# A change to a kernel

A Trainium2 kernel in Tile for eight cores. Each change is traced through the code before it is run; then its result is given, and at the end why.

## The inputs

From the reference program:

~~~python
kernel_name = 'mk_seq_postln_d1_jaxref_r8_20e676'
_drawn_inputs = setup_float32
def setup_float32(seed: int=0):
    np.random.seed(seed)
    _w = jnp.asarray
    def _L0_attn_setup():
        import jax, jax.numpy as jnp
        import numpy as np
        N_HEAD = 32
        ROPE_BASE = 10000.0
        def _rope_cos_sin(T, n_elem, dtype):
            theta = 1.0 / ROPE_BASE ** (jnp.arange(0, n_elem, 2, dtype=dtype) / n_elem)
            seq_idx = jnp.arange(T, dtype=dtype)
            idx_theta = jnp.outer(seq_idx, theta)
            idx_theta2 = jnp.concatenate([idx_theta, idx_theta], axis=-1)
            return (jnp.cos(idx_theta2), jnp.sin(idx_theta2))
        def _apply_rope(x, cos, sin):
            d2 = x.shape[-1] // 2
            rot = jnp.concatenate([-x[..., d2:], x[..., :d2]], axis=-1)
            return x * cos + rot * sin
        key = jax.random.key(0)
        k1, k2, k3, k4 = jax.random.split(key, 4)
        B, T, C = (1, 256, 512)
        s_in = 1.0 / np.sqrt(C)
        return {'x': jax.random.normal(k1, (B, T, C), jnp.float32), 'w_attn': jax.random.normal(k2, (3 * C, C), jnp.float32) * s_in, 'w_proj': jax.random.normal(k3, (C, C), jnp.float32) * s_in, 'adapter_wte': jax.random.normal(k4, (10, C), jnp.float32), 'gating': jnp.ones((1,), jnp.float32)}
    _L0_attn_in = _L0_attn_setup()
    def _L0_ffn_setup():
        import jax, jax.numpy as jnp
        import numpy as np
        TOP_K = 2
        SCALING = 32.0 / 64.0
        key = jax.random.key(0)
        ks = jax.random.split(key, 6)
        Bsz, S, Din, Dout, R, E = (4, 256, 512, 512, 64, 16)
        x = jax.random.normal(ks[0], (Bsz, S, Din), dtype=jnp.float32)
        base_w = jax.random.normal(ks[1], (Dout, Din), dtype=jnp.float32) * 0.02
        base_b = jax.random.normal(ks[2], (Dout,), dtype=jnp.float32) * 0.02
        A = jax.random.normal(ks[3], (R, Din), dtype=jnp.float32) * (1.0 / np.sqrt(Din))
        B = jax.random.normal(ks[4], (E, Dout, R), dtype=jnp.float32) * 0.02
        router_w = jax.random.normal(ks[5], (E, Din), dtype=jnp.float32) * 0.02
        return {'x': x, 'base_w': base_w, 'base_b': base_b, 'A': A, 'B': B, 'router_w': router_w}
    _L0_ffn_in = _L0_ffn_setup()
    _d = {'L0_attn_x': _L0_attn_in['x'], 'L0_attn_w_attn': _L0_attn_in['w_attn'], 'L0_attn_w_proj': _L0_attn_in['w_proj'], 'L0_attn_adapter_wte': _L0_attn_in['adapter_wte'], 'L0_attn_gating': _L0_attn_in['gating'], 'L0_ffn_base_w': _L0_ffn_in['base_w'], 'L0_ffn_base_b': _L0_ffn_in['base_b'], 'L0_ffn_A': _L0_ffn_in['A'], 'L0_ffn_B': _L0_ffn_in['B'], 'L0_ffn_router_w': _L0_ffn_in['router_w']}
    _x0 = _d['L0_attn_x']
    _d['L0_attn_x'] = jax.random.normal(jax.random.fold_in(jax.random.key(0), 1), (2, 1024, 512), dtype=_x0.dtype)
    del _x0
    return _d
def setup_float32(seed=0):
    import zlib
    import numpy as np
    out = dict(_drawn_inputs(seed))
    spreads = {}
    factors = {'L0_ffn_base_b': 3.179}
    for name, (base, spread) in spreads.items():
        noise = np.random.default_rng([zlib.crc32(name.encode()), seed]).standard_normal(out[name].shape)
        drawn = base * np.exp(spread * noise) if base else spread * noise
        out[name] = jnp.asarray(drawn.astype(out[name].dtype))
    for name, factor in factors.items():
        out[name] = (out[name] * factor).astype(out[name].dtype)
    return out
def setup_inputs():
    return {k: jnp.asarray(v).astype(jnp.bfloat16) for k, v in setup_float32(0).items()}
~~~

## The kernel

This version passes the check below. Parts that the changes do not touch are left out, as marked.

~~~python
import numpy as np
import ml_dtypes
import concourse.bass as bass
from concourse import mybir
from concourse.libnrt import (
    PhysicalAddress,
    get_dma_mask_from_physical,
    logical_to_physical_core_id,
)
BF = mybir.dt.bfloat16
F32 = mybir.dt.float32
I32 = mybir.dt.int32
U32 = mybir.dt.uint32
AF = mybir.ActivationFunctionType
ALU = mybir.AluOpType
AX = mybir.AxisListType
ET = mybir.EngineType
GROUPS = [list(range(8))]
BLOCKS = [(0, 512), (512, 512)]
CHUNKS = [(0, 512, 0), (512, 384, 1), (896, 128, 1)]
LIMIT = 280.0 * 280.0
NEG = -1.0e30
WARM = 8
FILL = [(1, 2), (1, 1), (1, 1)]
def input_shard_spec():
    return {"L0_attn_x": ("core_a", None, None)}
def _np_bf(a):
    return np.ascontiguousarray(a).astype(ml_dtypes.bfloat16)
def _constants():
    eye = np.eye(128, dtype=np.float32)
    rot = np.zeros((128, 256), np.float32)
# ... lines 32 to 63 left out
    amask = np.zeros((128, 4), np.float32)
# ... lines 65 to 87 left out
    f[:, 3] = ((np.arange(128) % 32) == 17).astype(np.float32)
    f[:, 4:20] = np.arange(16)[None, :]
    f[:, 20] = f[:, 3] * NEG
    return _np_bf(early), _np_bf(late), _np_bf(tab), f
def kernel(tc, ins, outs):
    nc = tc.nc
    with tc.sbuf_pool(name="sb", bufs=1) as pool, tc.sbuf_pool(name="rot", bufs=2) as rot, tc.psum_pool(
        name="ps", bufs=1
    ) as pp:
        with tc.manual_schedule(engines={ET.PE, ET.Activation, ET.DVE, ET.Pool, ET.SP}):
            _body(tc, nc, ins, outs, pool, rot, pp)
class Fill:
    def __init__(self):
        self.q = []
        self.held = False
    def add(self, *gens):
        self.q.extend(gens)
    def step(self, n=1):
        while n > 0 and self.q:
            g = self.q[0]
            try:
                v = next(g)
                n -= 1
            except StopIteration:
                self.q.pop(0)
                continue
            if v == "r" and len(self.q) > 1:
                self.q[0], self.q[1] = self.q[1], self.q[0]
    def drain(self):
        while self.q:
            self.step()
def _body(tc, nc, ins, outs, pool, rot, pp):
    PE, ACT, DVE, PO, SP = nc.tensor, nc.scalar, nc.vector, nc.gpsimd, nc.sync
    c_early, c_late, c_tab, c_f = _constants()
    NE, NL = c_early.shape[1], c_late.shape[1]
# ... lines 123 to 126 left out
    d_mbig = nc.inline_tensor(
        _np_bf(np.where(np.arange(896)[None, :] - 384 > np.arange(128)[:, None], NEG, 0.0)), name="c_mbig"
    )
    x = ins["L0_attn_x"]
    w = ins["L0_attn_w_attn"]
    NC = len(CHUNKS)
    cst = pool.tile([128, NE], BF, name="cst")
    cl = pool.tile([128, NL], BF, name="cl")
    tab = pool.tile([128, 1024], BF, name="tab")
    mbig = pool.tile([128, 896], BF, name="mbig")
    cf = pool.tile([128, 21], F32, name="cf")
    xt = pool.tile([128, 8, 512], BF, name="xt")
    wn = pool.tile([128, 3, 512], BF, name="wn")
    wte = pool.tile([10, 512], BF, name="wte")
    gat = pool.tile([128, 1], BF, name="gat")
    xres = pool.tile([128, NC, 512], BF, name="xres")
    w2n = pool.tile([128, 4, 128], BF, name="w2n")
    bn = pool.tile([128, 4, 2, 64], BF, name="bn")
    arn = pool.tile([128, 512], BF, name="arn")
    rtn = pool.tile([16, 512], BF, name="rtn")
    biasb = pool.tile([128, 512], BF, name="biasb")
# ... lines 148 to 176 left out
    for ci, (c0, cn, _) in enumerate(CHUNKS):
        T = cn // 4
# ... lines 179 to 188 left out
    amask = cl[:, o : o + 4]; o += 4
# ... lines 190 to 194 left out
    eps = cf[:, 0:1]
    mcol = cf[:, 1:2]
    ocol = cf[:, 2:3]
    hcol = cf[:, 3:4]
    hbig = cf[:, 20:21]
    iota16 = cf[:, 4:20]
    warm = pool.tile([128, 1], F32, name="warm")
    wz = pool.tile([128, 512], BF, name="wz")
# ... lines 203 to 205 left out
    xT = pool.tile([128, 4, 1024], BF, name="xT")
    wqT = pool.tile([128, 4, 256], BF, name="wqT")
    wkT = pool.tile([128, 4, 256], BF, name="wkT")
    wvT = pool.tile([128, 4, 128], BF, name="wvT")
    qa = [pool.tile([128, 1024], BF, name=f"qa{g}") for g in range(2)]
    ka = [pool.tile([128, 1024], BF, name=f"ka{g}") for g in range(2)]
    kd = [pool.tile([128, 1024], BF, name=f"kd{g}") for g in range(2)]
    odiag = [pool.tile([128, 1024], BF, name=f"odiag{g}") for g in range(2)]
    for g in range(2):
        PO.memset(odiag[g][:], 0.0)
    vaug = pool.tile([128, 8, 8, 32], BF, name="vaug")
    PO.memset(vaug[:, :, :, 16:32], 1.0)
    nmax = pool.tile([128, 1], F32, name="nmax")
    PO.memset(nmax[:], 0.0)
    acol = pool.tile([128, 1], F32, name="acol")
    PO.memset(acol[:], 1.0)
    combp = pool.tile([128, 128], BF, name="combp")
    PO.memset(combp[:], 0.0)
    SP.dma_start(out=mbig[:], in_=d_mbig[:, :])
    SP.dma_start(out=biasb[:], in_=ins["L0_ffn_base_b"][:].partition_broadcast(128))
    wteT = pool.tile([128, 4, 8, 10], BF, name="wteT")
    akb = [pool.tile([128, 4, 10], BF, name=f"akb{g}") for g in range(2)]
    avb = pool.tile([80, 128], BF, name="avb")
    oa = pool.tile([128, 1024], BF, name="oa")
    wsh = pool.tile([128, 1024], BF, name="wsh")
    wall = pool.tile([128, 8, 1024], BF, name="wall")
    AT = pool.tile([128, 4, 128], BF, name="AT")
    RT = pool.tile([128, 4, 16], BF, name="RT")
    gbuf = [pool.tile([128, 8, 512], BF, name=f"gbuf{c}") for c in range(NC)]
    ysend = [pool.tile([128, 8, cn // 4], BF, name=f"ysend{c}") for c, (_, cn, _) in enumerate(CHUNKS)]
    yrecv = [pool.tile([128, 8, cn // 4], BF, name=f"yrecv{c}") for c, (_, cn, _) in enumerate(CHUNKS)]
    for gb in gbuf:
        PO.memset(gb[:], 0.0)
    wpT = lambda i: wall[:, i, 0:512]
    bwT = lambda i: wall[:, 4 + i, 0:512]
    BT = lambda p: wall[:, p, 512:1024]
    obank = pp.tile([128, 512], F32, name="obank")
    def mt(dtype=F32):
        return pp.tile([128, 512 if dtype == F32 else 1024], dtype, name="m", tag="m", bufs=1)
    def st(dtype=F32):
        return pp.tile([128, 1024 if dtype == F32 else 2048], dtype, name="s", tag="s", bufs=3)
    def warmup(n):
        t = mt()
        for _ in range(n):
            PE.matmul(t[:], lhsT=wz[:, 0:128], rhs=wz[:], start=True, stop=True)
    def prep_w():
        for s, dst in ((1, wkT), (0, wqT)):
            t = st()
            for kt in range(4):
                PE.matmul(t[:, kt * 256 : kt * 256 + 256], lhsT=wn[:, s, kt * 128 : kt * 128 + 128],
                          rhs=rotm, start=True, stop=True)
            DVE.tensor_copy(dst[:, 0:2, :].rearrange("p a b -> p (a b)"), t[:, 0:512])
            ACT.copy(dst[:, 2:4, :].rearrange("p a b -> p (a b)"), t[:, 512:1024])
    def prep_wv(al):
        t = al(BF)
        for kt in range(4):
            PE.transpose(t[:, kt * 128 : kt * 128 + 128], wn[:, 2, kt * 128 : kt * 128 + 128], ident)
        DVE.tensor_copy(wvT[:].rearrange("p a b -> p (a b)"), t[:, 0:512])
    def xtrans(bi, al, act):
        c0, cn = BLOCKS[bi]
        t0 = c0 // 128
        for half in range(2):
            t = al(BF)
            tt = t[:, 0:1024].rearrange("p (k i c) -> p k i c", k=4, i=2)
            for i in range(2):
                for kt in range(4):
                    PE.transpose(tt[:, kt, i, :], xt[:, t0 + 2 * half + i, kt * 128 : kt * 128 + 128], ident)
            dst = xT[:, :, c0 + 256 * half : c0 + 256 * half + 256]
            src = tt.rearrange("p k i c -> p k (i c)")
            if act == 2:
                ACT.copy(dst, src)
            elif act:
                ACT.copy(dst[:, 2:4], src[:, 2:4])
                DVE.tensor_copy(dst[:, 0:2], src[:, 0:2])
            else:
                DVE.tensor_copy(dst, src)
            yield
    flags = {}
    def proj_qk(bi, al, first):
        c0, cn = BLOCKS[bi]
        sq = [rot.tile([128, 512], BF, name=f"sq{i}") for i in range(4)]
        kc = [rot.tile([128, 512], BF, name=f"kc{g}") for g in range(2)]
        def raw(wT, dst, off, g, s):
            t = al()
            for kt in range(4):
                PE.matmul(t[:, 0:cn], lhsT=wT[:, kt, g * 128 : g * 128 + 128],
                          rhs=xT[:, kt, c0 : c0 + cn], start=kt == 0, stop=kt == 3)
                if kt == 1 and not first:
                    yield
            if first:
                ACT.activation(s[:, 0:cn], t[:, 0:cn], AF.Square)
            DVE.tensor_tensor(out=dst[:, off : off + cn], in0=t[:, 0:cn], in1=tab[:, c0 : c0 + cn], op=ALU.mult)
            yield
        def fold(g):
            t = al()
            PE.matmul(t[:, 0:cn], lhsT=dupsum, rhs=kc[g][:, 0:cn], start=True, stop=True)
            if first:
                ACT.copy(ka[g][:, c0 : c0 + cn], t[:, 0:cn])
                DVE.tensor_copy(kd[g][:, c0 : c0 + cn], t[:, 0:cn])
            else:
                DVE.tensor_copy(ka[g][:, c0 : c0 + cn], t[:, 0:cn])
                PO.tensor_copy(kd[g][:, c0 : c0 + cn], ka[g][:, c0 : c0 + cn])
                PO.tensor_tensor(out=sq[2 + g][:, 0:cn], in0=kc[g][:, 0:cn], in1=kc[g][:, 0:cn], op=ALU.mult)
                PO.tensor_tensor(out=sq[g][:, 0:cn], in0=qa[g][:, c0 : c0 + cn], in1=qa[g][:, c0 : c0 + cn], op=ALU.mult)
            yield
        for g in range(2):
            yield from raw(wkT, kc[g], 0, g, sq[2 + g])
        if first:
            yield from fold(0)
        yield from raw(wqT, qa[0], c0, 0, sq[0])
        if first:
            yield from fold(1)
        yield from raw(wqT, qa[1], c0, 1, sq[1])
        if not first:
            for g in range(2):
                yield from fold(g)
        if first:
            oq, ok = ones_k, ones_k
        else:
            oq, ok = ones_q, ones_q
        return sq, oq, ok
    def vproj(bi, al, act=False):
        c0, cn = BLOCKS[bi]
        t0, nt = c0 // 128, cn // 128
        t = al()
        for i in range(nt):
            for kt in range(4):
                PE.matmul(t[:, i * 128 : i * 128 + 128], lhsT=xT[:, kt, c0 + i * 128 : c0 + i * 128 + 128],
                          rhs=wvT[:, kt, :], start=kt == 0, stop=kt == 3)
            if i == 1:
                yield "h"
        (ACT.copy if act else DVE.tensor_copy)(vaug[:, t0 : t0 + nt, :, 0:16], t[:, 0:cn].rearrange("p (t h d) -> p t h d", t=nt, h=8))
        yield
    def bound(bi, al, sqs):
        sq, oq, ok = sqs
        c0, cn = BLOCKS[bi]
        DVE.memset(nmax[0:64, :], 0.0)
        t = al()
        for i in range(4):
            PE.matmul(t[32 * i : 32 * i + 32, 0:cn], lhsT=oq if i < 2 else ok, rhs=sq[i][:, 0:cn], start=True, stop=True)
        mx = rot.tile([128, 1], F32, name="mx")
        DVE.tensor_reduce(out=mx[:], in_=t[:, 0:cn], axis=AX.X, op=ALU.max)
        nb = rot.tile([128, 1], BF, name="nb")
        DVE.tensor_tensor(out=nb[:], in0=nmax[:], in1=mx[:], op=ALU.max)
        DVE.tensor_copy(nmax[:], nb[:])
        yield
        t = al(BF)
        PE.transpose(t[0:1, 0:128], nb[:], ident)
        m2 = rot.tile([1, 2], F32, name="m2")
        DVE.tensor_reduce(out=m2[:], in_=t[0:1, 0:128].rearrange("p (a b) -> p a b", a=2), axis=AX.X, op=ALU.max)
        flag = rot.tile([1, 1], I32, name="flag")
        DVE.tensor_scalar(out=flag[:], in0=m2[:, 0:1], scalar1=m2[:, 1:2], scalar2=LIMIT, op0=ALU.mult, op1=ALU.is_gt)
        if bi:
            DVE.tensor_tensor(out=flag[:], in0=flag[:], in1=flags[bi - 1][:], op=ALU.max)
        flags[bi] = flag
        yield
    def adapter_prep():
        t = mt(BF)
        for kt in range(4):
            PE.transpose(t[:, kt * 10 : kt * 10 + 10], wte[:, kt * 128 : kt * 128 + 128], ident[0:10, 0:10])
        DVE.tensor_copy(wteT[:], t[:, 0:40].rearrange("p (k a) -> p k a", k=4).unsqueeze(2).to_broadcast([128, 4, 8, 10]))
        gatf = pool.tile([128, 1], F32, name="gatf")
        DVE.tensor_copy(gatf[:], gat[:])
        yield
        t = mt()
        for g in range(2):
            for kt in range(4):
                PE.matmul(t[:, g * 10 : g * 10 + 10], lhsT=wkT[:, kt, g * 128 : g * 128 + 128],
                          rhs=wteT[:, kt, 0, :], start=kt == 0, stop=kt == 3)
        akt = pool.tile([128, 20], BF, name="akt")
        DVE.tensor_copy(akt[:], t[:, 0:20])
        yield
        t = mt()
        for kt in range(4):
            PE.matmul(t[0:80, 0:128], lhsT=wteT[:, kt, :, :].rearrange("p a b -> p (a b)"), rhs=wvT[:, kt, :],
                      start=kt == 0, stop=kt == 3)
        DVE.scalar_tensor_tensor(out=avb[:], in0=t[0:80, 0:128], scalar=gatf[0:80, :], in1=vmask[0:80, :],
                                 op0=ALU.mult, op1=ALU.mult)
        yield
        t = mt()
        PE.matmul(t[:, 0:20], lhsT=duptop, rhs=akt[:], start=True, stop=True)
        for g in range(2):
            DVE.scalar_tensor_tensor(out=akb[g][:], in0=t[:, g * 10 : g * 10 + 10].unsqueeze(1).to_broadcast([128, 4, 10]),
                                     scalar=acol[:], in1=amask.unsqueeze(2).to_broadcast([128, 4, 10]),
                                     op0=ALU.mult, op1=ALU.mult)
        yield
    def adapter_block(bi):
        c0, cn = BLOCKS[bi]
        t0, nt = c0 // 128, cn // 128
        t = mt()
        pa = rot.tile([128, 4, 8, 10], F32, name="pa")
        mx = rot.tile([128, 4, 8], F32, name="amx")
        for i in range(nt):
            for g in range(2):
                PE.matmul(t[:, i * 80 + g * 40 : i * 80 + g * 40 + 40],
                          lhsT=qa[g][:, c0 + i * 128 : c0 + i * 128 + 128],
                          rhs=akb[g][:].rearrange("p a b -> p (a b)"), start=True, stop=True)
        v = t[:, 0 : nt * 80].rearrange("p (t h k) -> p t h k", t=nt, h=8)
        DVE.tensor_reduce(out=mx[:, 0:nt], in_=v, axis=AX.X, op=ALU.max)
        DVE.tensor_tensor(out=pa[:, 0:nt], in0=v, in1=mx[:, 0:nt].unsqueeze(3).to_broadcast([128, nt, 8, 10]), op=ALU.subtract)
        yield
        pe_ = rot.tile([128, 4, 8, 10], BF, name="pe_")
        ACT.activation(pe_[:, 0:nt].rearrange("p t h k -> p (t h k)"), pa[:, 0:nt].rearrange("p t h k -> p (t h k)"),
                       AF.Exp, scale=1.0 / float(np.sqrt(512.0)))
        yield
        sm = rot.tile([128, 4, 8], F32, name="asm")
        DVE.tensor_reduce(out=sm[:, 0:nt], in_=pe_[:, 0:nt], axis=AX.X, op=ALU.add)
        DVE.reciprocal(sm[:, 0:nt], sm[:, 0:nt])
        pn = rot.tile([128, 4, 8, 10], BF, name="pn")
        DVE.tensor_tensor(out=pn[:, 0:nt], in0=pe_[:, 0:nt], in1=sm[:, 0:nt].unsqueeze(3).to_broadcast([128, nt, 8, 10]), op=ALU.mult)
        yield
        t = mt(BF)
        for i in range(nt):
            PE.transpose(t[0:80, i * 128 : i * 128 + 128], pn[:, i].rearrange("p h k -> p (h k)"), ident)
        paT = rot.tile([80, 512], BF, name="paT")
        DVE.tensor_copy(paT[:, 0:cn], t[0:80, 0:cn])
        yield
        t = mt()
        PE.matmul(t[:, 0:cn], lhsT=avb[:], rhs=paT[:, 0:cn], start=True, stop=True)
        DVE.tensor_copy(oa[:, c0 : c0 + cn], t[:, 0:cn])
        yield
    def wprep():
        t = mt(BF)
        for ot in range(4):
            PE.transpose(t[:, ot * 128 : ot * 128 + 128], w2n[:, ot, :], ident)
            PE.transpose(t[:, 512 + ot * 128 : 512 + ot * 128 + 128], bn[:, ot].rearrange("p e r -> p (e r)"), ident)
        DVE.tensor_copy(wsh[:], t[:])
        with tc.collective(replica_groups=GROUPS, shared_outs=[wall[:]], sems=1, alternate_barrier_sems=True) as cc:
            (r,) = cc.sems
            inc = cc.remote_dma_broadcast_einops(wall[:], wsh[:], remote_sem=r, repeat="R p f -> S p R f")
            cc.wait_inc(r, inc, acquire=[wall[:]])
        yield
        t = mt(BF)
        for it in range(4):
            PE.transpose(t[:, it * 128 : it * 128 + 128], arn[:, it * 128 : it * 128 + 128], ident)
        for it in range(4):
            PE.transpose(t[:, 512 + it * 16 : 512 + it * 16 + 16], rtn[:, it * 128 : it * 128 + 128], ident[0:16, 0:16])
        DVE.tensor_copy(AT[:].rearrange("p a b -> p (a b)"), t[:, 0:512])
        DVE.tensor_copy(RT[:].rearrange("p a b -> p (a b)"), t[:, 512:576])
        yield
    def guard(bi):
        c0, cn = BLOCKS[bi]
        t0, nt = c0 // 128, cn // 128
        rv = nc.values_load(flags[bi][0:1, 0:1], skip_runtime_bounds_check_because="the flag is 0 or 1")
        with tc.If(rv > 0):
            DVE.tensor_copy(acol[:], mcol)
            for g in range(2):
                t = st()
                PE.matmul(t[:, 0:cn], lhsT=sumonly, rhs=qa[g][:, c0 : c0 + cn], start=True, stop=True)
                DVE.tensor_scalar(out=qa[g][:, c0 : c0 + cn], in0=t[:, 0:cn], scalar1=hcol, scalar2=None, op0=ALU.add)
                DVE.tensor_scalar(out=ka[g][:, 0 : c0 + cn], in0=ka[g][:, 0 : c0 + cn], scalar1=mcol, scalar2=ocol,
                                  op0=ALU.mult, op1=ALU.add)
                DVE.tensor_scalar(out=kd[g][:, c0 : c0 + cn], in0=kd[g][:, c0 : c0 + cn], scalar1=0.0, scalar2=hbig,
                                  op0=ALU.mult, op1=ALU.add)
            with tc.For_i(0, nt, 1) as i:
                off = i * 128 + c0
                qi = rot.tile([128, 2, 128], BF, name="g_qi", bufs=1)
                ki = rot.tile([128, 2, 128], BF, name="g_ki", bufs=1)
                qh = rot.tile([128, 2, 4, 128], BF, name="g_qh", bufs=1)
                vi = rot.tile([128, 8, 32], BF, name="g_vi", bufs=1)
                mi = rot.tile([128, 512], BF, name="g_mi", bufs=1)
                mp = rot.tile([128, 2, 4, 32], BF, name="g_mp", bufs=1)
                mq = rot.tile([128, 1], F32, name="g_mq", bufs=1)
                am = amask.unsqueeze(2).to_broadcast([128, 4, 128])
                for g in range(2):
                    DVE.tensor_copy(qi[:, g, :], qa[g][:, bass.ds(off, 128)])
                    DVE.tensor_copy(ki[:, g, :], ka[g][:, bass.ds(off, 128)])
                    DVE.tensor_tensor(out=qh[:, g], in0=qi[:, g, :].unsqueeze(1).to_broadcast([128, 4, 128]), in1=am, op=ALU.mult)
                DVE.tensor_copy(vi[:], vaug[:, bass.ds(i + t0, 1), :, :].rearrange("p a h d -> p (a h) d"))
                DVE.tensor_copy(mi[:], mbig[:, bass.ds(384 - i * 128, 512)])
# ... lines 476 to 486 left out
                for g in range(2):
# ... lines 488 to 497 left out
                    pd = rot.tile([128, 4, 128], BF, name="g_pd", bufs=1)
                    ACT.activation(pd[:].rearrange("p a b -> p (a b)"), t[:, 0:512], AF.Exp, scale=0.25)
                    t = st()
                    for j in range(4):
                        PE.matmul(t[:, j * 128 : j * 128 + 128], lhsT=vi[:, 4 * g : 4 * g + 4, :].rearrange("p a b -> p (a b)"),
                                  rhs=pd[:, j, :], start=True, stop=True)
                    for j in range(4):
                        DVE.tensor_copy(odiag[g][32 * j : 32 * j + 32, bass.ds(off, 128)],
                                        t[32 * j : 32 * j + 32, j * 128 : j * 128 + 128])
    def units(ci):
        c0, cn, _ = CHUNKS[ci]
        t0, nt = c0 // 128, cn // 128
        segs = [(kt, 0, cn) for kt in range(t0)] + [(t0 + i, i * 128, cn - i * 128) for i in range(nt)]
        out, cur, used = [], [], 0
        for kt, q0, n in segs:
            while n:
                diag = kt >= t0 and q0 == (kt - t0) * 128
                m = min(128 if diag else n, 512 - used)
                cur.append((kt, q0, m, used, diag))
                q0, n, used = q0 + m, n - m, used + m
                if used == 512:
                    out.append((512, cur))
                    cur, used = [], 0
        if cur:
            out.append((used, cur))
        return out
    osb = {}
    pend = []
    def s_unit(ci, g, b):
        c0 = CHUNKS[ci][0]
        S = [st(), st()]
        nseg = len(b[1])
        for i, (kt, q0, n, col, diag) in enumerate(b[1]):
            lk = kd if diag else ka
            for hh in range(2):
                for pr in range(2):
                    j = 2 * pr + hh
                    PE.matmul(S[pr][:, hh * 512 + col : hh * 512 + col + n],
                              lhsT=lk[g][32 * j : 32 * j + 32, kt * 128 : kt * 128 + 128],
                              rhs=qa[g][32 * j : 32 * j + 32, c0 + q0 : c0 + q0 + n],
                              start=i == 0, stop=i == nseg - 1, tile_position=(32 * j, 0))
        P = [rot.tile([128, 2, 512], BF, name=f"P{pr}", bufs=4) for pr in range(2)]
        for pr in range(2):
            ACT.activation(P[pr][:, :, 0 : b[0]], S[pr][:].rearrange("p (a b) -> p a b", a=2)[:, :, 0 : b[0]],
                           AF.Exp, scale=0.25)
            for kt, q0, n, col, diag in b[1]:
                if diag:
                    v = P[pr][:, :, col : col + 128]
                    PO.affine_select(out=v, in_=v, pattern=[[0, 2], [1, 128]], base=0, channel_multiplier=-1,
                                     compare_op=ALU.is_ge, fill=0.0)
        return P
    def pv_unit(ci, g, b, P, first, last):
        cn = CHUNKS[ci][1]
        ns = len(b[1])
        for si, (kt, q0, n, col, diag) in enumerate(b[1]):
            for j in range(4):
                PE.matmul(obank[32 * j : 32 * j + 32, q0 : q0 + n], lhsT=vaug[:, kt, 4 * g + j, :],
                          rhs=P[j // 2][:, j % 2, col : col + n], start=first and si == 0, stop=last and si == ns - 1,
                          tile_position=(0, 32 * j))
        if last:
            ob = rot.tile([128, 512], BF, name=f"ob{g}")
            c0 = CHUNKS[ci][0]
            DVE.tensor_tensor(out=ob[:, 0:cn], in0=obank[:, 0:cn], in1=odiag[g][:, c0 : c0 + cn], op=ALU.add)
            osb[ci, g] = ob
    def attention(ci, fill, na, nb, flush=False):
        bl = units(ci)
        for g in range(2):
            for bi, b in enumerate(bl):
                P = s_unit(ci, g, b)
                while len(pend) > 1:
                    pv_unit(*pend.pop(0))
                    if pend[0][4]:
                        break
                fill(na)
                pend.append((ci, g, b, P, bi == 0, bi == len(bl) - 1))
                fill(nb)
        if flush:
            while pend:
                pv_unit(*pend.pop(0))
    def normalize(ci, al):
        c0, cn, _ = CHUNKS[ci]
        T = cn // 4
        nt = cn // 128
        tl = al()
        for i in range(nt):
            for g in range(2):
                PE.matmul(tl[:, i * 8 : i * 8 + 8], lhsT=osb[ci, g][:, i * 128 : i * 128 + 128], rhs=lsel[g],
                          start=g == 0, stop=g == 1)
        rl = rot.tile([128, 4, 8], F32, name="rl")
        DVE.reciprocal(rl[:, 0:nt].rearrange("p a b -> p (a b)"), tl[:, 0 : nt * 8])
        rx = rot.tile([128, 4, 8, 16], BF, name="rx")
        DVE.tensor_copy(rx[:, 0:nt], rl[:, 0:nt].unsqueeze(3).to_broadcast([128, nt, 8, 16]))
        yield
        tv = al()
        for g in range(2):
            PE.matmul(tv[:, 0:cn], lhsT=selv[g], rhs=osb[ci, g][:, 0:cn], start=g == 0, stop=g == 1)
        yv = rot.tile([128, 512], BF, name="yv")
        (ACT.copy if ci == NC - 1 else DVE.tensor_copy)(yv[:, 0:cn], tv[:, 0:cn])
        yield
        tr = al()
        for i in range(nt):
            PE.matmul(tr[:, i * 128 : i * 128 + 128], lhsT=rx[:, i].rearrange("p a b -> p (a b)"), rhs=ident,
                      start=True, stop=True)
        DVE.tensor_tensor(out=yv[:, 0:cn], in0=tr[:, 0:cn], in1=yv[:, 0:cn], op=ALU.mult)
        for half in range(2):
            DVE.tensor_tensor(out=ysend[ci][:, 4 * half : 4 * half + 4, :].rearrange("p a b -> p (a b)"),
                              in0=yv[:, 0:cn], in1=oa[:, c0 : c0 + cn], op=ALU.add)
        with tc.collective(replica_groups=GROUPS, shared_outs=[yrecv[ci][:]], sems=1, alternate_barrier_sems=True) as cc:
            (r,) = cc.sems
            inc = cc.remote_dma_broadcast_einops(yrecv[ci][:], ysend[ci][:].rearrange("p a b -> p (a b)"), remote_sem=r,
                                                 rearrange="R p (S t) -> S p R t")
            cc.wait_inc(r, inc, acquire=[yrecv[ci][:]])
        for _ in range(4 if ci < NC - 1 else 1):
            yield
    def layernorm(t, T, out, pre):
        st_ = rot.tile([128, 1, 6], F32, name=pre + "st")
        DVE.bn_stats(out=st_[:T, 0, :], in_=t)
        mv = rot.tile([128, 2], F32, name=pre + "mv")
        DVE.bn_aggr(out=mv[:T], in_=st_[:T])
        rs = rot.tile([128, 1], F32, name=pre + "rs")
        ACT.activation(rs[:T], mv[:T, 1:2], AF.Ln, bias=eps[:T])
        ACT.activation(rs[:T], rs[:T], AF.Exp, scale=-0.5)
        DVE.tensor_scalar(out=out, in0=t, scalar1=mv[:T, 0:1], scalar2=rs[:T], op0=ALU.subtract, op1=ALU.mult)
    def tail(ci, al):
        c0, cn, _ = CHUNKS[ci]
        T = cn // 4
        ys = rot.tile([128, 4, 128], BF, name="ys")
        bsel = (pid_s // 4) * 4
        DVE.tensor_copy(ys[:, :, 0:T], yrecv[ci][:, bass.ds(bsel, 4), :])
        t = al()
        PE.matmul(t[:T, 0:512], lhsT=ident[0:T, 0:T], rhs=xres[:T, ci, :], start=True, stop=False)
        for i in range(4):
            PE.matmul(t[:T, 0:512], lhsT=ys[:, i, 0:T], rhs=wpT(i), start=False, stop=i == 3)
            if i == 1:
                yield
        x1 = rot.tile([128, 512], BF, name="x1")
        layernorm(t[:T, 0:512], T, x1[:T], "a")
        yield
        yield
        t = al(BF)
        for i in range(4):
            PE.transpose(t[:, i * T : i * T + T], x1[:T, i * 128 : i * 128 + 128], ident[0:T, 0:T])
        x1T = rot.tile([128, 4, 128], BF, name="x1T")
        DVE.tensor_copy(x1T[:, :, 0:T], t[:, 0 : 4 * T].rearrange("p (a b) -> p a b", a=4))
        yield
        t = al()
        for i in range(4):
            PE.matmul(t[:T, 0:16], lhsT=x1T[:, i, 0:T], rhs=RT[:, i, :], start=i == 0, stop=i == 3)
        for i in range(4):
            PE.matmul(t[:, 128 : 128 + T], lhsT=AT[:, i, :], rhs=x1T[:, i, 0:T], start=i == 0, stop=i == 3)
        lo = rot.tile([128, 16], F32, name="lo")
        DVE.tensor_copy(lo[:T], t[:T, 0:16])
        m8 = rot.tile([128, 8], F32, name="m8")
        DVE.max(out=m8[:T], in_=lo[:T])
        nm = rot.tile([128, 1], F32, name="nm")
        DVE.tensor_scalar(out=nm[:T], in0=m8[:T, 0:1], scalar1=-1.0, scalar2=None, op0=ALU.mult)
        ex = rot.tile([128, 16], F32, name="ex")
        zz = rot.tile([128, 1], F32, name="zz")
        ACT.activation(ex[:T], lo[:T], AF.Exp, bias=nm[:T], accum_out=zz[:T])
        h2 = rot.tile([128, 128], BF, name="h2")
        DVE.tensor_copy(h2[:, 0:T], t[:, 128 : 128 + T])
        i8 = rot.tile([128, 8], U32, name="i8")
        DVE.max_index(out=i8[:T], in_max=m8[:T], in_values=lo[:T])
        i2 = rot.tile([128, 2], F32, name="i2")
        DVE.tensor_copy(i2[:T], i8[:T, 0:2])
        mk = rot.tile([128, 16], F32, name="mk")
        DVE.tensor_scalar(out=mk[:T], in0=iota16[:T], scalar1=i2[:T, 0:1], scalar2=None, op0=ALU.is_equal)
        DVE.scalar_tensor_tensor(out=mk[:T], in0=iota16[:T], scalar=i2[:T, 1:2], in1=mk[:T], op0=ALU.is_equal, op1=ALU.add)
        s12 = rot.tile([128, 1], F32, name="s12")
        DVE.scalar_tensor_tensor(out=ex[:T], in0=ex[:T], scalar=1.0, in1=mk[:T], op0=ALU.mult, op1=ALU.mult,
                                 accum_out=s12[:T])
        DVE.tensor_scalar(out=zz[:T], in0=zz[:T], scalar1=1e-6, scalar2=s12[:T], op0=ALU.mult, op1=ALU.add)
        DVE.reciprocal(zz[:T], zz[:T])
        DVE.tensor_scalar(out=combp[:T, 0:16], in0=ex[:T], scalar1=zz[:T], scalar2=0.5, op0=ALU.mult, op1=ALU.mult)
        x1b = rot.tile([128, 512], BF, name="x1b")
        PO.tensor_tensor(out=x1b[:T], in0=x1[:T], in1=biasb[:T], op=ALU.add)
        mm = [(x1T[:, i, 0:T], bwT(i)) for i in range(4)] + [(ident[0:T, 0:T], x1b[:T, :])]
        tz = None
        if ci == NC - 1:
            tz = al()
            for i, (l, r) in enumerate(mm):
                PE.matmul(tz[:T, 0:512], lhsT=l, rhs=r, start=i == 0, stop=False)
            mm = []
        yield
        yield
        yield
        t = al(BF)
        PE.transpose(t[:, 0:T], combp[:T, :], ident[0:T, 0:T])
        cT = rot.tile([128, 128], BF, name="cT")
        DVE.tensor_copy(cT[:, 0:T], t[:, 0:T])
        yield
        ut = rot.tile([128, 8, 128], BF, name="ut")
        npt = min(8, 512 // T)
        for p0 in range(0, 8, npt):
            n = min(npt, 8 - p0)
            t = al()
            for p in range(n):
                PE.matmul(t[:, p * T : p * T + T], lhsT=rep[p0 + p], rhs=cT[:, 0:T], start=True, stop=True)
            DVE.tensor_tensor(out=ut[:, p0 : p0 + n, 0:T], in0=t[:, 0 : n * T].rearrange("p (a b) -> p a b", a=n),
                              in1=h2[:, 0:T].unsqueeze(1).to_broadcast([128, n, T]), op=ALU.mult)
            yield
        t = al() if tz is None else tz
        mm += [(ut[:, p, 0:T], BT(p)) for p in range(8)]
        for i, (l, r) in enumerate(mm):
            PE.matmul(t[:T, 0:512], lhsT=l, rhs=r, start=tz is None and i == 0, stop=i == len(mm) - 1)
            if i % 2 and i < len(mm) - 1:
                yield
        x2 = rot.tile([128, 512], BF, name="x2")
        layernorm(t[:T, 0:512], T, x2[:T], "b")
        gb = gbuf[ci]
        with tc.collective(replica_groups=GROUPS, shared_outs=[gb[:]], sems=1, alternate_barrier_sems=True) as cc:
            (r,) = cc.sems
            for arm in tc.SwitchCoreId([ET.Pool], n=128):
# ... lines 711 to 714 left out
                pa = PhysicalAddress.from_phys(tgt, node_id=arm.node_id_4)
                cc.remote_dma(gb[:T, rank, :], x2[:T, :], remote_sem=r, pid=pa.pnc, routing_id=pa.rid,
                              dma_engine_mask=get_dma_mask_from_physical(me, tgt))
                if rank == 0:
# ... lines 719 to 728 left out
        yield
    def run(gen):
        while True:
            try:
                next(gen)
            except StopIteration as e:
                return e.value
    def idle(n):
        for _ in range(n):
            yield
    fa, fb = Fill(), Fill()
    warmup(WARM)
    run(xtrans(0, st, 1))
    prep_w()
    sqs = run(proj_qk(0, st, True))
    b0 = bound(0, st, sqs)
    next(b0)
    prep_wv(mt)
    xg = xtrans(1, st, 2)
    next(xg)
    run(b0)
    run(xg)
    run(vproj(0, st, True))
    guard(0)
    def block1():
        sqs = yield from proj_qk(1, st, False)
        yield from bound(1, st, sqs)
        yield from vproj(1, st)
    fa.add(block1())
    fb.add(wprep(), adapter_prep(), adapter_block(0))
    attention(0, lambda n: (fa.step(n), fb.step(1)), *FILL[0])
    fa.drain()
    fb.drain()
    guard(1)
    def ready(ci):
        while (ci, 1) not in osb:
            yield
    fb.add(ready(0), normalize(0, mt), adapter_block(1), tail(0, mt), ready(1), normalize(1, mt))
    attention(1, fb.step, *FILL[1])
    attention(2, fb.step, *FILL[2], flush=True)
    fb.drain()
    run(normalize(2, st))
    run(tail(1, st))
    run(tail(2, st))
~~~

## The check

Each version is built for the chip and then run in the instruction-level simulator with its race detector on. The run must end, and the outputs must be finite and agree with the reference within bounds. A version can fail by a data race, a semaphore race, a deadlock, NaN or inf, wrong values, a read of memory that it has not written, or a refusal by the build. The simulator fills memory that was never written with NaN and refuses most reads of bytes that still belong to an earlier tile. Tile gives a tile its slot at its first write; tiles of one tag take their slots in the order in which the code first writes them, while other ready work may be reordered; a deadlock over slots is found when the kernel is built.

## Change 1, to the kernel above

~~~diff
--- before.py
+++ after.py
@@ -99,20 +99,19 @@
 class Fill:
     def __init__(self):
         self.q = []
-        self.held = False
+        self.kind = None
     def add(self, *gens):
         self.q.extend(gens)
-    def step(self, n=1):
-        while n > 0 and self.q:
-            g = self.q[0]
+    def step(self, act=True):
+        while self.q:
+            if self.kind == "A" and not act:
+                return
             try:
-                v = next(g)
-                n -= 1
+                self.kind = next(self.q[0])
+                return
             except StopIteration:
                 self.q.pop(0)
-                continue
-            if v == "r" and len(self.q) > 1:
-                self.q[0], self.q[1] = self.q[1], self.q[0]
+                self.kind = None
     def drain(self):
         while self.q:
             self.step()
@@ -217,14 +216,15 @@
     PO.memset(vaug[:, :, :, 16:32], 1.0)
     nmax = pool.tile([128, 1], F32, name="nmax")
     PO.memset(nmax[:], 0.0)
-    acol = pool.tile([128, 1], F32, name="acol")
-    PO.memset(acol[:], 1.0)
+    acol = [pool.tile([128, 1], F32, name=f"acol{b}") for b in range(2)]
+    for b in range(2):
+        PO.memset(acol[b][:], 1.0)
     combp = pool.tile([128, 128], BF, name="combp")
     PO.memset(combp[:], 0.0)
     SP.dma_start(out=mbig[:], in_=d_mbig[:, :])
     SP.dma_start(out=biasb[:], in_=ins["L0_ffn_base_b"][:].partition_broadcast(128))
     wteT = pool.tile([128, 4, 8, 10], BF, name="wteT")
-    akb = [pool.tile([128, 4, 10], BF, name=f"akb{g}") for g in range(2)]
+    akb = [[pool.tile([128, 4, 10], BF, name=f"akb{b}{g}") for g in range(2)] for b in range(2)]
     avb = pool.tile([80, 128], BF, name="avb")
     oa = pool.tile([128, 1024], BF, name="oa")
     wsh = pool.tile([128, 1024], BF, name="wsh")
@@ -295,6 +295,8 @@
             if first:
                 ACT.activation(s[:, 0:cn], t[:, 0:cn], AF.Square)
             DVE.tensor_tensor(out=dst[:, off : off + cn], in0=t[:, 0:cn], in1=tab[:, c0 : c0 + cn], op=ALU.mult)
+            if not first:
+                DVE.tensor_tensor(out=s[:, 0:cn], in0=dst[:, off : off + cn], in1=dst[:, off : off + cn], op=ALU.mult)
             yield
         def fold(g):
             t = al()
@@ -305,8 +307,6 @@
             else:
                 DVE.tensor_copy(ka[g][:, c0 : c0 + cn], t[:, 0:cn])
                 PO.tensor_copy(kd[g][:, c0 : c0 + cn], ka[g][:, c0 : c0 + cn])
-                PO.tensor_tensor(out=sq[2 + g][:, 0:cn], in0=kc[g][:, 0:cn], in1=kc[g][:, 0:cn], op=ALU.mult)
-                PO.tensor_tensor(out=sq[g][:, 0:cn], in0=qa[g][:, c0 : c0 + cn], in1=qa[g][:, c0 : c0 + cn], op=ALU.mult)
             yield
         for g in range(2):
             yield from raw(wkT, kc[g], 0, g, sq[2 + g])
@@ -384,9 +384,9 @@
         yield
         t = mt()
         PE.matmul(t[:, 0:20], lhsT=duptop, rhs=akt[:], start=True, stop=True)
-        for g in range(2):
-            DVE.scalar_tensor_tensor(out=akb[g][:], in0=t[:, g * 10 : g * 10 + 10].unsqueeze(1).to_broadcast([128, 4, 10]),
-                                     scalar=acol[:], in1=amask.unsqueeze(2).to_broadcast([128, 4, 10]),
+        for b, g in ((0, 0), (0, 1), (1, 0), (1, 1)):
+            DVE.scalar_tensor_tensor(out=akb[b][g][:], in0=t[:, g * 10 : g * 10 + 10].unsqueeze(1).to_broadcast([128, 4, 10]),
+                                     scalar=acol[b][:], in1=amask.unsqueeze(2).to_broadcast([128, 4, 10]),
                                      op0=ALU.mult, op1=ALU.mult)
         yield
     def adapter_block(bi):
@@ -399,11 +399,11 @@
             for g in range(2):
                 PE.matmul(t[:, i * 80 + g * 40 : i * 80 + g * 40 + 40],
                           lhsT=qa[g][:, c0 + i * 128 : c0 + i * 128 + 128],
-                          rhs=akb[g][:].rearrange("p a b -> p (a b)"), start=True, stop=True)
+                          rhs=akb[bi][g][:].rearrange("p a b -> p (a b)"), start=True, stop=True)
         v = t[:, 0 : nt * 80].rearrange("p (t h k) -> p t h k", t=nt, h=8)
         DVE.tensor_reduce(out=mx[:, 0:nt], in_=v, axis=AX.X, op=ALU.max)
         DVE.tensor_tensor(out=pa[:, 0:nt], in0=v, in1=mx[:, 0:nt].unsqueeze(3).to_broadcast([128, nt, 8, 10]), op=ALU.subtract)
-        yield
+        yield "A"
         pe_ = rot.tile([128, 4, 8, 10], BF, name="pe_")
         ACT.activation(pe_[:, 0:nt].rearrange("p t h k -> p (t h k)"), pa[:, 0:nt].rearrange("p t h k -> p (t h k)"),
                        AF.Exp, scale=1.0 / float(np.sqrt(512.0)))
@@ -448,7 +448,7 @@
         t0, nt = c0 // 128, cn // 128
         rv = nc.values_load(flags[bi][0:1, 0:1], skip_runtime_bounds_check_because="the flag is 0 or 1")
         with tc.If(rv > 0):
-            DVE.tensor_copy(acol[:], mcol)
+            DVE.tensor_copy(acol[bi][:], mcol)
             for g in range(2):
                 t = st()
                 PE.matmul(t[:, 0:cn], lhsT=sumonly, rhs=qa[g][:, c0 : c0 + cn], start=True, stop=True)
@@ -536,6 +536,8 @@
                               lhsT=lk[g][32 * j : 32 * j + 32, kt * 128 : kt * 128 + 128],
                               rhs=qa[g][32 * j : 32 * j + 32, c0 + q0 : c0 + q0 + n],
                               start=i == 0, stop=i == nseg - 1, tile_position=(32 * j, 0))
+        return S
+    def exp_unit(S, b):
         P = [rot.tile([128, 2, 512], BF, name=f"P{pr}", bufs=4) for pr in range(2)]
         for pr in range(2):
             ACT.activation(P[pr][:, :, 0 : b[0]], S[pr][:].rearrange("p (a b) -> p a b", a=2)[:, :, 0 : b[0]],
@@ -559,18 +561,19 @@
             c0 = CHUNKS[ci][0]
             DVE.tensor_tensor(out=ob[:, 0:cn], in0=obank[:, 0:cn], in1=odiag[g][:, c0 : c0 + cn], op=ALU.add)
             osb[ci, g] = ob
-    def attention(ci, fill, na, nb, flush=False):
+    def attention(ci, fill, flush=False):
         bl = units(ci)
         for g in range(2):
             for bi, b in enumerate(bl):
-                P = s_unit(ci, g, b)
-                while len(pend) > 1:
+                S = s_unit(ci, g, b)
+                fill(True)
+                P = exp_unit(S, b)
+                while len(pend) > 0:
                     pv_unit(*pend.pop(0))
-                    if pend[0][4]:
+                    if pend and pend[0][4]:
                         break
-                fill(na)
                 pend.append((ci, g, b, P, bi == 0, bi == len(bl) - 1))
-                fill(nb)
+                fill(False)
         if flush:
             while pend:
                 pv_unit(*pend.pop(0))
@@ -614,9 +617,11 @@
         DVE.bn_stats(out=st_[:T, 0, :], in_=t)
         mv = rot.tile([128, 2], F32, name=pre + "mv")
         DVE.bn_aggr(out=mv[:T], in_=st_[:T])
+        yield "A"
         rs = rot.tile([128, 1], F32, name=pre + "rs")
         ACT.activation(rs[:T], mv[:T, 1:2], AF.Ln, bias=eps[:T])
         ACT.activation(rs[:T], rs[:T], AF.Exp, scale=-0.5)
+        yield
         DVE.tensor_scalar(out=out, in0=t, scalar1=mv[:T, 0:1], scalar2=rs[:T], op0=ALU.subtract, op1=ALU.mult)
     def tail(ci, al):
         c0, cn, _ = CHUNKS[ci]
@@ -631,8 +636,9 @@
             if i == 1:
                 yield
         x1 = rot.tile([128, 512], BF, name="x1")
-        layernorm(t[:T, 0:512], T, x1[:T], "a")
-        yield
+        yield from layernorm(t[:T, 0:512], T, x1[:T], "a")
+        x1b = rot.tile([128, 512], BF, name="x1b")
+        PO.tensor_tensor(out=x1b[:T], in0=x1[:T], in1=biasb[:T], op=ALU.add)
         yield
         t = al(BF)
         for i in range(4):
@@ -651,11 +657,16 @@
         DVE.max(out=m8[:T], in_=lo[:T])
         nm = rot.tile([128, 1], F32, name="nm")
         DVE.tensor_scalar(out=nm[:T], in0=m8[:T, 0:1], scalar1=-1.0, scalar2=None, op0=ALU.mult)
+        if al is mt:
+            h2 = rot.tile([128, 128], BF, name="h2")
+            DVE.tensor_copy(h2[:, 0:T], t[:, 128 : 128 + T])
+        yield "A"
         ex = rot.tile([128, 16], F32, name="ex")
         zz = rot.tile([128, 1], F32, name="zz")
         ACT.activation(ex[:T], lo[:T], AF.Exp, bias=nm[:T], accum_out=zz[:T])
-        h2 = rot.tile([128, 128], BF, name="h2")
-        DVE.tensor_copy(h2[:, 0:T], t[:, 128 : 128 + T])
+        if al is not mt:
+            h2 = rot.tile([128, 128], BF, name="h2")
+            DVE.tensor_copy(h2[:, 0:T], t[:, 128 : 128 + T])
         i8 = rot.tile([128, 8], U32, name="i8")
         DVE.max_index(out=i8[:T], in_max=m8[:T], in_values=lo[:T])
         i2 = rot.tile([128, 2], F32, name="i2")
@@ -669,8 +680,6 @@
         DVE.tensor_scalar(out=zz[:T], in0=zz[:T], scalar1=1e-6, scalar2=s12[:T], op0=ALU.mult, op1=ALU.add)
         DVE.reciprocal(zz[:T], zz[:T])
         DVE.tensor_scalar(out=combp[:T, 0:16], in0=ex[:T], scalar1=zz[:T], scalar2=0.5, op0=ALU.mult, op1=ALU.mult)
-        x1b = rot.tile([128, 512], BF, name="x1b")
-        PO.tensor_tensor(out=x1b[:T], in0=x1[:T], in1=biasb[:T], op=ALU.add)
         mm = [(x1T[:, i, 0:T], bwT(i)) for i in range(4)] + [(ident[0:T, 0:T], x1b[:T, :])]
         tz = None
         if ci == NC - 1:
@@ -678,7 +687,6 @@
             for i, (l, r) in enumerate(mm):
                 PE.matmul(tz[:T, 0:512], lhsT=l, rhs=r, start=i == 0, stop=False)
             mm = []
-        yield
         yield
         yield
         t = al(BF)
@@ -703,7 +711,7 @@
             if i % 2 and i < len(mm) - 1:
                 yield
         x2 = rot.tile([128, 512], BF, name="x2")
-        layernorm(t[:T, 0:512], T, x2[:T], "b")
+        yield from layernorm(t[:T, 0:512], T, x2[:T], "b")
         gb = gbuf[ci]
         with tc.collective(replica_groups=GROUPS, shared_outs=[gb[:]], sems=1, alternate_barrier_sems=True) as cc:
             (r,) = cc.sems
@@ -754,19 +762,30 @@
         sqs = yield from proj_qk(1, st, False)
         yield from bound(1, st, sqs)
         yield from vproj(1, st)
+    def both(act):
+        fa.step(act)
+        fb.step(act)
+    def chunk0(act):
+        fa.step(act)
+        fa.step(act)
+        fb.step(act)
+    def ready(ci):
+        while (ci, 1) not in osb:
+            yield
     fa.add(block1())
-    fb.add(wprep(), adapter_prep(), adapter_block(0))
-    attention(0, lambda n: (fa.step(n), fb.step(1)), *FILL[0])
+    fb.add(wprep())
+    attention(0, chunk0)
     fa.drain()
     fb.drain()
     guard(1)
-    def ready(ci):
-        while (ci, 1) not in osb:
-            yield
-    fb.add(ready(0), normalize(0, mt), adapter_block(1), tail(0, mt), ready(1), normalize(1, mt))
-    attention(1, fb.step, *FILL[1])
-    attention(2, fb.step, *FILL[2], flush=True)
+    fa.add(adapter_prep(), adapter_block(0), adapter_block(1))
+    fb.add(ready(0), normalize(0, mt), tail(0, mt), ready(1), normalize(1, mt), tail(1, mt))
+    attention(1, both)
+    attention(2, both, flush=True)
+    fa.drain()
+    last = Fill()
+    last.add(normalize(2, st), tail(2, st))
+    while last.q:
+        last.step()
+        fb.step()
     fb.drain()
-    run(normalize(2, st))
-    run(tail(1, st))
-    run(tail(2, st))
~~~

### Trace

1. The hunks in order.
 - `Fill`: `held` becomes `kind`; `step(act)` advances one generator by one yield, and stays put after an `"A"` when `act` is false.
 - `acol`, `akb`: now one per block (small SBUF tiles).
 - `raw`, `fold`: for block 1 the squares move from Pool to DVE, into `sq`.
 - `adapter_prep`, `adapter_block`, `guard`: index `acol[b]`, `akb[b][g]`; an `"A"` yield comes before the Exp.
 - `s_unit` is split into `s_unit` (returns `S`) and `exp_unit`; tag "s", 3 slots of 2 banks.
 - `attention`: `fill(True)` between scores and exp, `fill(False)` after PV; at most one pending unit.
 - `layernorm` becomes a generator with two yields; its `t` is a PSUM tile (tag "m" under `mt`).
 - `tail`: `x1b` earlier, `h2` earlier for `mt`, an `"A"` yield, one yield removed.
 - End of `_body`: adapter work moves to `fa` during `attention(1)`, beside `normalize`/`tail` in `fb`; `tail(1, mt)` joins `fb`; `last` runs `normalize(2, st)` and `tail(2, st)`.

2. Block 1 squares. `DVE.tensor_tensor(out=s..., in0=dst..., in1=dst...)` follows the DVE write of the same `dst` range; both inputs are the same SBUF bytes, so they start in one quadrant. `raw` gets `sq[2+g]` for k and `sq[g]` for q, the four tiles that the removed Pool lines wrote. `bound` reads them after `proj_qk` returns. This place closes.

3. `acol` and `akb`. `PO.memset(acol[b][:], 1.0)` writes both; `guard(bi)` rewrites `acol[bi]`. `adapter_prep` now runs after both guards and writes four `akb` tiles from the one `t[:, 0:20]`. Does block 0 still get the value matching its `qa`? `guard(1)` touches only `acol[1]` and `qa` columns 512 on, so `acol[0]` still matches columns 0 to 511. Closed by the index `bi`.

4. Tag "s" during `attention(0)`. `units(0)` packs 512+384+256+128 columns into units of 512, 512, 256: three units, two `g`, six trips, twelve fills. Could `S` (2 slots) plus a `raw` tile held over `if kt == 1 and not first: yield` exhaust 3 slots? At `fill(True)` `S` holds two and `raw` the third. At the next `s_unit` both `S` slots have been read by the earlier `exp_unit` on ACT, so its matmuls wait only on earlier code. `fb` then holds `wprep`, which uses `mt`. Two "s" tiles from fills never overlap; closed by `fa` being the sole `st` user there.

5. PV bookkeeping. `while len(pend) > 0` pops the one pending entry; `if pend and pend[0][4]` guards the empty list. After `attention(0)` one entry remains, `(0, 1, unit 3)`; it is popped in the first trip of `attention(1)`, after `fill(True)` and before `fill(False)`. There `osb[0, 1]` is set. `obank` is still used in unit order.

6. The fills of `attention(1)`. `units(1)`: four segments of 384, then 384, 256, 128, total 2304, gives five units; two `g`, ten trips, twenty fills, f1 to f20, odd ones true. Each is `fa.step(act)` then `fb.step(act)`.
 - f1: fa `adapter_prep` to yield 1; fb `ready(0)` yields, as `osb[0,1]` is missing.
 - f2: fa yield 2; fb `ready` ends, `normalize(0)` to its first yield (`rx`).
 - f3: fa yield 3 (`avb`); fb second yield (`yv`).
 - f4: fa yield 4 (`akb`); fb `tr`, `ysend`, collective, first of four yields.
 - f5: fa `adapter_block(0)` to `"A"`; fb yield.
 - f6: fa returns at once, `"A"` and not `act`; fb yield.
 - f7: fa Exp, yield; fb fourth yield.
 - f8: fa `pn`, yield; fb `normalize` ends, `tail(0, mt)` starts.
 - f9: fa transposes, `paT`, yield.
 - f10: fa writes `oa[:, 0:512]`.

7. First question from that table: who writes `oa` before `normalize(0)` reads it? At f4 the line is `in0=yv[:, 0:cn], in1=oa[:, c0 : c0 + cn]`. The only printed write is `DVE.tensor_copy(oa[:, c0 : c0 + cn], t[:, 0:cn])` in `adapter_block`, at f10. Before the change, `adapter_block(0)` was in `fb` and `fb.drain()` ran before `attention(1)`; that order is gone. So chunk 0's `ysend` is formed, in program order, from bytes not written. This is a fault: NaN into `ysend`, or a refused read.

8. Second question: can two generators share tag "m", which has `bufs=1`? Neither `normalize` nor the adapter steps hold an `mt` tile over a yield: each DVE read is in the same step as its matmuls. `tail` does hold one. At f8 it does `t = al()`, writes the residual matmul with `start=True, stop=False`, then `wpT(0)` and `wpT(1)`, then `if i == 1: yield`. The tile is unfinished: matmuls for i = 2, 3 and the `layernorm` reads remain.

9. At f9 `fa.step(True)` comes first, with `adapter_block(0)` past `pn`. It runs `t = mt(BF)` and `PE.transpose(t[0:80, ...])`. That is the next "m" tile's first write; it needs the single slot, which `tail`'s `t` holds until `bn_stats` and the final `tensor_scalar` in `layernorm` have read it. Those wait for matmuls i = 2, 3, emitted by `fb.step` after the transposes. All five engines are in `manual_schedule`, which by its name and use keeps each queue in program order. The Trainium skill's tensor engine page states that only LDWEIGHTS is pulled ahead and MATMULs stay in program order, so on PE the transposes stand before the matmuls that would free the slot.

10. The cycle: transpose waits for release of `tail`'s `t`; the release waits for matmuls i = 2, 3; those are behind the transpose on PE. It does not depend on timing or data. Could other ready work slip ahead? With PE listed in `manual_schedule` the printed code leaves that order fixed. Another meeting follows regardless: across `layernorm`'s two new yields the DVE read `in0=t` comes after `fa`'s later `mt` users, whose DVE reads would stand before it.

11. The end part. `last` uses `st` while `fb` uses `mt`, so those do not share a tag. `tail(2, st)` holds `tz` plus one more "s" tile at a time, within three. `normalize(1)` and `tail(1)` are sequential in `fb`. `x1b` moved earlier reads `x1` after its DVE write. For `mt`, `h2` is copied before the `"A"` yield, so that `t` is finished there. These close. The left-out lines of `tail` and `guard` are not needed.

12. Weighing. Two faults are certain in program order: the read of `oa` at f4 before its write at f10, and the single "m" slot held by `tail(0)` at f8 and claimed at f9. The second is a slot deadlock, which is found when the kernel is built; the first would show in the simulator unless the builder refuses an unwritten tile sooner. Forecast: deadlock over tag "m", with the unwritten `oa` read as the nearest alternative.

Verdict before the run: it deadlocks (chance of passing: 3 in 100).

### Result

The version deadlocked.

~~~text
concourse.bass_interp.DeadlockException: Deadlock detected!
Tile m_1081 (needed by I-1082, InstMatmult from kernel.py::419) is waiting for a slot of tag 'm' (without tag= or offset=, a tile's tag is its name) of pool 'ps' (bufs=1); all of that tag's slots are held by m_1067.
If the tiles on a line above must be live at the same time, raise bufs= for their tag or give some of them another tag.
Core 0, ins I-1083, InstMatmult from kernel.py::419 deadlocked waiting for instruction I-1082, InstMatmult from kernel.py::419 to start in instruction I-1083
Core 0, ins I-1084, InstMatmult from kernel.py::419 deadlocked waiting for instruction I-1083, InstMatmult from kernel.py::419 to start in instruction I-1084
Core 0, ins I-1087, InstTensorCopy from kernel.py::421 deadlocked waiting for instruction I-1083, InstMatmult from kernel.py::419 to complete in instruction I-1087
Core 0, ins I-1087, InstTensorCopy from kernel.py::421 deadlocked waiting for instruction I-1085, InstMatmult from kernel.py::419 to complete in instruction I-1087
Core 0, ins I-1087, InstTensorCopy from kernel.py::421 deadlocked waiting for instruction I-1084, InstMatmult 
~~~

## Trying a fix

Step 9 found it: I-1082 to I-1085 are the four transposes of `adapter_block(0)`, I-1087 its `paT` copy; `m_1081` is its tile, `m_1067` that of `tail(0, mt)`. The message is cut. The repair needs another tag, step 7's order, and one `combp` per chunk.

~~~diff
--- before.py
+++ after.py
@@ -220,6 +220,7 @@
     for b in range(2):
         PO.memset(acol[b][:], 1.0)
-    combp = pool.tile([128, 128], BF, name="combp")
-    PO.memset(combp[:], 0.0)
+    combp = [pool.tile([128, 128], BF, name=f"combp{c}") for c in range(NC)]
+    for cb in combp:
+        PO.memset(cb[:], 0.0)
     SP.dma_start(out=mbig[:], in_=d_mbig[:, :])
     SP.dma_start(out=biasb[:], in_=ins["L0_ffn_base_b"][:].partition_broadcast(128))
@@ -361,5 +362,5 @@
         yield
     def adapter_prep():
-        t = mt(BF)
+        t = st(BF)
         for kt in range(4):
             PE.transpose(t[:, kt * 10 : kt * 10 + 10], wte[:, kt * 128 : kt * 128 + 128], ident[0:10, 0:10])
@@ -368,5 +369,5 @@
         DVE.tensor_copy(gatf[:], gat[:])
         yield
-        t = mt()
+        t = st()
         for g in range(2):
             for kt in range(4):
@@ -376,5 +377,5 @@
         DVE.tensor_copy(akt[:], t[:, 0:20])
         yield
-        t = mt()
+        t = st()
         for kt in range(4):
             PE.matmul(t[0:80, 0:128], lhsT=wteT[:, kt, :, :].rearrange("p a b -> p (a b)"), rhs=wvT[:, kt, :],
@@ -383,5 +384,5 @@
                                  op0=ALU.mult, op1=ALU.mult)
         yield
-        t = mt()
+        t = st()
         PE.matmul(t[:, 0:20], lhsT=duptop, rhs=akt[:], start=True, stop=True)
         for b, g in ((0, 0), (0, 1), (1, 0), (1, 1)):
@@ -393,5 +394,5 @@
         c0, cn = BLOCKS[bi]
         t0, nt = c0 // 128, cn // 128
-        t = mt()
+        t = st()
         pa = rot.tile([128, 4, 8, 10], F32, name="pa")
         mx = rot.tile([128, 4, 8], F32, name="amx")
@@ -415,5 +416,5 @@
         DVE.tensor_tensor(out=pn[:, 0:nt], in0=pe_[:, 0:nt], in1=sm[:, 0:nt].unsqueeze(3).to_broadcast([128, nt, 8, 10]), op=ALU.mult)
         yield
-        t = mt(BF)
+        t = st(BF)
         for i in range(nt):
             PE.transpose(t[0:80, i * 128 : i * 128 + 128], pn[:, i].rearrange("p h k -> p (h k)"), ident)
@@ -421,7 +422,8 @@
         DVE.tensor_copy(paT[:, 0:cn], t[0:80, 0:cn])
         yield
-        t = mt()
+        t = st()
         PE.matmul(t[:, 0:cn], lhsT=avb[:], rhs=paT[:, 0:cn], start=True, stop=True)
         DVE.tensor_copy(oa[:, c0 : c0 + cn], t[:, 0:cn])
+        oadone.add(bi)
         yield
     def wprep():
@@ -523,4 +525,5 @@
         return out
     osb = {}
+    oadone = set()
     pend = []
     def s_unit(ci, g, b):
@@ -680,5 +683,5 @@
         DVE.tensor_scalar(out=zz[:T], in0=zz[:T], scalar1=1e-6, scalar2=s12[:T], op0=ALU.mult, op1=ALU.add)
         DVE.reciprocal(zz[:T], zz[:T])
-        DVE.tensor_scalar(out=combp[:T, 0:16], in0=ex[:T], scalar1=zz[:T], scalar2=0.5, op0=ALU.mult, op1=ALU.mult)
+        DVE.tensor_scalar(out=combp[ci][:T, 0:16], in0=ex[:T], scalar1=zz[:T], scalar2=0.5, op0=ALU.mult, op1=ALU.mult)
         mm = [(x1T[:, i, 0:T], bwT(i)) for i in range(4)] + [(ident[0:T, 0:T], x1b[:T, :])]
         tz = None
@@ -691,5 +694,5 @@
         yield
         t = al(BF)
-        PE.transpose(t[:, 0:T], combp[:T, :], ident[0:T, 0:T])
+        PE.transpose(t[:, 0:T], combp[ci][:T, :], ident[0:T, 0:T])
         cT = rot.tile([128, 128], BF, name="cT")
         DVE.tensor_copy(cT[:, 0:T], t[:, 0:T])
@@ -771,5 +774,5 @@
         fb.step(act)
     def ready(ci):
-        while (ci, 1) not in osb:
+        while (ci, 1) not in osb or CHUNKS[ci][2] not in oadone:
             yield
     fa.add(block1())
~~~

Adapter tiles end within one step, so two `S` tiles plus one adapter tile fit the three "s" slots; `fb` alone uses "m". `ready` now holds `normalize(0)` until f10 has written `oa`. Separate `combp` tiles stop `tail(2, st)` and a tail in `fb` from overwriting each other between yields, for two more 256-byte rows. Remaining risks are SBUF space, the interleaved order of the collectives and the left-out gather lines, but every printed wait looks backward. Chance of passing: 82 in 100.

The patched version passed the check.

The pass confirms that moving the adapter tiles to tag "s" and gating `ready` together remove the deadlock; no run tested either alone, nor the version on a chip. The patch cures the fault, but the gate also delays `rx` and `yv`, which never read `oa`. Three claims are false: the repair "needs another tag", it needs "one `combp` per chunk", and a single one risked "overwriting". By the fills, the gate puts the start of `tail(0, mt)` at f16, where `fa.step` has just finished the last tile of `adapter_block(1)`, so with the gate the two would not meet on tag "m" either; the other tag makes that independent of the fill count. `tail(2, st)` transposes its `combp` before `tail(1, mt)` writes.

## Why change 1 failed

The rule is visible in `mt()` (`tag="m", bufs=1`): a tile's first write waits until the tag's only slot is released.

The first kernel has the same yield in `tail`. There, once `attention` begins, `fb` is the sole user of tag "m", and it runs one generator at a time, so a tile held open met no second claim. The adapter generators stood in that same queue.

On a chip. The build stops while the instructions are being ordered, so no program exists and nothing reaches a chip.

The trace in hindsight. The forecast was right; steps 8 and 9 decided it. Step 1 miscounts: the diff removes two plain yields from `tail`, not one. Step 3's "touches only" holds for `acol` and `qa` alone, since `guard(1)` also writes `ka`, `kd` and `odiag`, which the adapter code does not read.

Step 9 rested partly on a guess, that `manual_schedule` "keeps each queue in program order"; I-1083 waiting for I-1082 to start, and I-1084 for I-1083, agrees with it. The result settles step 10's doubt whether other ready work could slip ahead.

The second fault, the early read of `oa` in step 7, stands in the code, but no run showed it by itself. The patched version lacks it: `ready(0)` tests `CHUNKS[ci][2] not in oadone`, and `oadone.add(bi)` follows the write of `oa`.

To carry over. When a change makes two generators take turns on one tile tag, list each yield at which either still holds a tile, and count the held tiles plus the one that the other claims next against `bufs`. Check also that every buffer passed between them is written before the other's first read.
